# A change to a kernel

A Trainium2 kernel in raw Bass. Each change is traced through the code before it is run; then its result is given, and at the end why.

## The inputs

From the reference program:

~~~python
kernel_name = 'mk_seq_preln_d2_jaxref_r4_d2b7ec'
~~~

The reference program's inputs, by name, type and shape:

~~~text
L0_attn_x: float32 [4, 1024, 256]
L0_attn_wq_c: float32 [256]
L0_attn_wq_b: float32 [256]
L0_attn_wk_c: float32 [256]
L0_attn_wk_b: float32 [256]
L0_attn_wv_c: float32 [256]
L0_attn_wv_b: float32 [256]
L0_attn_wo_c: float32 [256]
L0_attn_wo_b: float32 [256]
L0_ffn_gate_W: float32 [8, 256]
L0_ffn_W_gate: float32 [8, 1024, 256]
L0_ffn_W_up: float32 [8, 1024, 256]
L0_ffn_W_down: float32 [8, 256, 1024]
L1_attn_w_in: float32 [256, 768]
L1_attn_w_gate: float32 [256, 512]
L1_attn_b_gate: float32 [512]
L1_attn_amplitudes: float32 [16, 21]
L1_attn_sharpness: float32 [16, 21]
L1_attn_offsets: float32 [16, 21]
L1_ffn_weight_fp8: float32 [256, 256]
L1_ffn_bias: float32 [256]
L1_ffn_input_scale: float32 [1]
L1_ffn_weight_scale: float32 [1]
~~~

## The kernel

This version passes the check below. Parts that the changes do not touch are left out, as marked.

~~~python
import numpy as np
from contextlib import ExitStack
from itertools import chain
import concourse.bass as bass
from concourse import mybir
FP32 = mybir.dt.float32
BF16 = mybir.dt.bfloat16
FP32R = mybir.dt.float32r
I32 = mybir.dt.int32
ALU = mybir.AluOpType
ACT = mybir.ActivationFunctionType
AX = mybir.AxisListType
P = 128
B, S, D = 4, 1024, 256
N = B * S
NT = N // P
BT = S // P
DC = D // P
H, HD = 16, 16
GH = 4
NG = H // GH
VW = HD + 1
EXPERTS, F = 8, 1024
FC = F // P
LN_EPS = 1e-5
SINKHORN_EPS, SINKHORN_ITERS = 0.05, 20
MOE_TILES = 2 * NT + EXPERTS - 1
SCORE_SCALE = HD ** -0.5
HALF = 512
# ... lines 30 to 32 left out
PAIR = 2
HEAD_ROWS = P // PAIR
# ... lines 35 to 37 left out
FP8_MAX = 448.0
LN_EXP = "natural_log_exp_and_others"
DMA = 16
class Steps:
    def __init__(self, sem):
        self.sem, self.n = sem, 0
    def of(self, instruction):
        instruction.then_inc(self.sem, 1)
        self.n += 1
        return self.n
class Slots:
    def __init__(self, n, order, emptied, base=None):
        self.n, self.order, self.emptied = n, list(order), emptied
        self.at, self.value, count = {}, {}, dict(base or {})
        for i, job in enumerate(self.order):
            count[job[0]] = count.get(job[0], 0) + 1
            self.at[job], self.value[job] = i, count[job[0]]
    def slot(self, job):
        return self.at[job] % self.n
    def wait_empty(self, e, job):
        if self.at[job] >= self.n:
            before = self.order[self.at[job] - self.n]
            e.wait_ge(self.emptied[before[0]], self.value[before])
# ... lines 61 to 63 left out
    def __call__(self, name, shape, dtype=FP32):
# ... lines 65 to 67 left out
class Machine:
    ENGINES = 5
    def __init__(self, nc, ctx):
        self.nc, self.ctx = nc, ctx
        self.keep = Arena(nc)
        self.psum = ctx.enter_context(nc.psum_tensor("psum", [P, 8 * HALF], FP32))[:, :]
# ... lines 74 to 78 left out
    def sem(self, name):
        return self.ctx.enter_context(self.nc.semaphore(name))
    def wide(self, slot):
        return self.psum[:, slot * S:(slot + 1) * S]
# ... lines 83 to 86 left out
def across(row, parts):
    return bass.AP(tensor=row.tensor, offset=row.offset, ap=[[0, parts], *[list(x) for x in row.ap]])
def widen(ap, n):
    return bass.AP(tensor=ap.tensor, offset=ap.offset, ap=[*[list(a) for a in ap.ap], [0, n]])
def repeat(ap, n):
    a = [list(x) for x in ap.ap]
    return bass.AP(tensor=ap.tensor, offset=ap.offset, ap=[a[0], [0, n], *a[1:]])
# ... lines 94 to 98 left out
    for _ in program:
# ... lines 100 to 102 left out
        sb = m.keep
# ... lines 104 to 106 left out
        m.ones = sb("ones", [P, P])
        m.head_ones = sb("head_ones", [P, P // HD], BF16)
        m.ones16 = sb("ones16", [P, P // HD], BF16)
        m.before = sb("before", [P, P])
# ... lines 111 to 132 left out
        self.stats, self.mv = sb(name + "stats", [P, BT, 6]), sb(name + "mv", [P, BT, 2])
        self.v, self.y, self.t = (sb(name + x, [P, BT]) for x in "vyt")
    def moments(self, e, x):
        steps = self.m.dve
# ... lines 137 to 144 left out
        steps = self.m.act
# ... lines 146 to 149 left out
    def rows(self, e, n, x, xn, normed, factor=None):
        steps = self.m.dve
# ... lines 152 to 169 left out
        sem = m.sem
        self.var_ready, self.root_ready = sem("p_var_ready"), sem("p_root_ready")
        self.w_in = sem("p_w_in")
        self.x_in = [sem(f"p_x_in{i}") for i in range(2)]
# ... lines 174 to 178 left out
        self.normed, self.turn_full, self.turned = sem("p_normed"), sem("p_turn_full"), sem("p_turned")
        self.qk_full, self.high, self.squared = sem("p_qk_full"), sem("p_high"), sem("p_squared")
        self.low = sem("p_low")
# ... lines 182 to 184 left out
    UNITS = 2 * DC
# ... lines 186 to 188 left out
    def prepare(self, sb, weights, biases, parts, x_dram, combine=None):
# ... lines 190 to 196 left out
        self.split = [sb(n + f"part{i}", [P, 2, S]) for i in range(PARTS)]
        self.square = sb(n + "square", [P, 2, S], BF16)
        self.norm.allocate(sb, n)
        self.src = x_dram.rearrange("(b t p) d -> b p t d", p=P, t=BT)
# ... lines 201 to 204 left out
        order = [("turn", 0, c) for c in range(DC)]
# ... lines 206 to 214 left out
        self.ring = Slots(4, order, {"turn": self.s.turned, "qk": self.s.low, "norm": self.s.norm_out,
                                     "v": self.s.v_out}, {k: layer * n for k, n in done.items()})
# ... lines 217 to 302 left out
        n, job = self.unit(b, u), ("norm", b, u)
        ps = self.m.wide(self.ring.slot(job))[0:P // HD, :]
# ... lines 305 to 412 left out
        ps = self.m.wide(self.ring.slot(("norm", b, u)))[0:P // HD, :]
# ... lines 414 to 420 left out
        sem = m.sem
# ... lines 422 to 424 left out
        m, s, steps = self.m, self.m.bound, self.m.dve
# ... lines 426 to 461 left out
        s, steps = self.m.bound, self.m.act
# ... lines 463 to 471 left out
        sem = m.sem
        self.m, self.om, self.la = m, om, la
        self.sb = sb = Arena(m.nc)
        self.wo, self.bo = sb("wo", [P, DC, D]), sb("bo", [P, D])
        self.gate = sb("gate", [P, DC, EXPERTS])
        self.x, self.x1, self.xn1 = (sb(f"c_{name}", [P, BT, D]) for name in ("x", "x1", "xn1"))
        self.omT, self.xnT = (sb(f"c_{name}", [P, DC, S]) for name in ("omT", "xnT"))
# ... lines 479 to 484 left out
        self.w_in, self.x_in, self.x_biased = sem("c_w_in"), sem("c_x_in"), sem("c_x_biased")
        self.om_full, self.om_out = sem("c_om_full"), sem("c_om_out")
        self.wo_full, self.wo_out = sem("c_wo_full"), sem("c_wo_out")
        self.normed = sem("c_normed")
# ... lines 489 to 493 left out
        for dst, src in ((self.wo[:, :, :], self.t["wo"].rearrange("(c p) n -> p c n", p=P)),
                         (self.bo[:, :], across(self.t["bo"], P)),
                         (self.gate[:, :, :], self.t["gate"].rearrange("(c p) n -> p c n", p=P))):
# ... lines 497 to 516 left out
        kind, b = job[0], job[1]
        if kind not in self.IN_PSUM:
            return
        ps = self.m.wide(slots.slot(job))
# ... lines 521 to 552 left out
        kind, b = job[0], job[1]
        ps = self.m.wide(slots.slot(job)) if kind in self.IN_PSUM else None
# ... lines 555 to 595 left out
        self.src = parts.rearrange("o i b (h d) t -> o i b d h t", d=HD)
# ... lines 597 to 608 left out
        for op, slots, dst in ((0, Q_SLOTS, self.qa), (1, K_SLOTS, self.ka)):
# ... lines 610 to 617 left out
class Attention:
# ... lines 619 to 623 left out
    def __init__(self, m, layer, v, qk, tables, om, order, close=None):
        self.v, self.qk = v, qk
        sem, n = m.sem, f"a{layer}_"
        self.m, self.layer, self.tables, self.om, self.order, self.close = m, layer, tables, om, order, close
# ... lines 628 to 651 left out
        for at in range(len(self.order)):
# ... lines 653 to 680 left out
        self.ring = Slots(3, [w for w in work if w[0] in in_psum], emptied)
# ... lines 682 to 691 left out
        self.bias = [table]
# ... lines 693 to 703 left out
        for at in range(2):
# ... lines 705 to 732 left out
        for pieces, arrived in ((self.FIRST, self.first_in[n % 2]), (self.OTHERS, self.others_in[n % 2])):
# ... lines 734 to 769 left out
    def score_pe(self, e, w):
        _, at, half, kt = w
        s, pair = at % 2, int(w[0] == "score1")
        ps = self.m.wide(self.ring.slot(w))
# ... lines 774 to 777 left out
        for side in range(PAIR):
            rows = self.qk.rows(side)
            mm = e.matmul(ps[:, side * HALF:(side + 1) * HALF],
# ... lines 781 to 801 left out
    def act(self, e):
        for w in self.work:
            if w[0] == "score0":
                n = self.eighth(*w[1:])
                probs = self.probs_of(n, 0)
                if self.tables is None:
                    e.wait_ge(self.scored, PAIR * n + 1)
                    self.wait_probs(e, n)
                    e.activation(probs, self.m.wide(self.ring.slot(w)), ACT.Exp,
                                 scale=SCORE_SCALE).then_inc(self.exped[0], 1)
# ... lines 812 to 814 left out
            elif w[0] == "score1":
# ... lines 816 to 821 left out
                e.activation(self.probs_of(n, 1), self.m.wide(self.ring.slot(w)), ACT.Exp,
                             scale=SCORE_SCALE).then_inc(self.exped[1], 1)
# ... lines 824 to 844 left out
    def shift_rows(self, e):
        e.wait_ge(self.qk.made, 2 * PAIR * (self.layer + 1))
        for s in range(2):
            for side in range(PAIR):
                at = side * HEAD_ROWS
                row = self.qk.qa[at:at + 1, s, :, :].rearrange("p i (n c) -> p (i n) c", c=P).bitcast(FP32R)
                e.tensor_scalar(row, repeat(self.m.ones[at:at + 1, :], PAIR * BT), self.m.shift[at:at + 1, 0:1], None,
                                ALU.mult).then_inc(self.shifted, 1)
    def dve(self, e):
        steps = self.m.dve
        self.shift_rows(e)
        for w in self.work:
            if w[0] == "score0" and self.tables is not None:
# ... lines 858 to 864 left out
                e.scalar_tensor_tensor(
                    out=self.probs_of(n, 0).rearrange("p (h q) -> p h q", h=PAIR),
                    in0=self.m.wide(self.ring.slot(w)).rearrange("p (h q) -> p h q", h=PAIR), scalar=SCORE_SCALE,
                    in1=self.bias_of(*w[1:], slice(0, PAIR)), op0=ALU.mult, op1=ALU.add).then_inc(self.biased[0], 1)
            elif w[0] == "score1" and self.tables is not None:
# ... lines 870 to 872 left out
                e.scalar_tensor_tensor(
                    out=third, in0=self.bias_of(*w[1:], slice(PAIR, PAIR + 1)).rearrange("p h q -> p (h q)"),
                    scalar=1.0 / SCORE_SCALE, in1=third, op0=ALU.mult, op1=ALU.add).then_inc(self.biased[1], 1)
# ... lines 876 to 913 left out
class SlowAttention:
    def __init__(self, m, layer, v, qk, tables, om, order, fast):
        self.v, self.qk, self.fast = v, qk, fast
        self.m, self.layer, self.tables, self.om, self.order = m, layer, tables, om, order
# ... lines 918 to 923 left out
        self.DVE = PAIR + GH * BT * (1 + self.biased) + self.biased + 2 + GH * BT * self.biased + 3
# ... lines 925 to 932 left out
            self.bias, self.mirrored = (sb(n + x, [P, GH, self.TW]) for x in ("bias", "mirrored"))
    def maxima_ready(self, at):
        return self.DVE * at + PAIR + GH * BT * (1 + self.biased) + self.biased + 2
    def sync(self, e):
        e.wait_ge(self.qk.loaded[1], DMA * self.qk.DMAS)
        for at, (g, b) in enumerate(self.order):
# ... lines 939 to 941 left out
            if self.tables is not None:
                for i in range(GH):
                    for which, dst in enumerate((self.bias, self.mirrored)):
                        row = self.tables[which, g * GH + i, :]
# ... lines 946 to 948 left out
            for part in range(PARTS):
                for i in range(GH):
                    row = (i % PAIR) * HEAD_ROWS + part
                    e.dma_start(self.qk.qa[row:row + 1, 0, i // PAIR, :],
                                self.rmp[i * BT:(i + 1) * BT, part, :]).then_inc(self.loaded, DMA)
    def wait_loaded(self, e, at, maxima):
        e.wait_ge(self.loaded, DMA * (at * self.DMAS + self.qk.DMAS + self.TABLES + (PARTS * GH if maxima else 0)))
    def scores(self, e, i, kt, keys_first):
        left, right = (self.qk.ka, self.qk.qa) if keys_first else (self.qk.qa, self.qk.ka)
        rows = self.qk.rows(i % PAIR)
        for j in range(S // HALF):
            mm = e.matmul(self.m.wide(0)[:, j * HALF:(j + 1) * HALF],
                          left[rows, 0, i // PAIR, kt * P:(kt + 1) * P].bitcast(FP32R),
                          right[rows, 0, i // PAIR, j * HALF:(j + 1) * HALF].bitcast(FP32R), start=True, stop=True)
        mm.then_inc(self.by_pe, 1)
    def pe(self, e):
        O = self.m.wide(3)
        for at, (g, b) in enumerate(self.order):
# ... lines 967 to 996 left out
    def dve(self, e):
        ps = self.m.wide(0)
        e.wait_ge(self.qk.made, 2 * PAIR * (self.layer + 1))
        for at, (g, b) in enumerate(self.order):
# ... lines 1001 to 1007 left out
            for k in range(GH * BT):
                i, t = k // BT, k % BT
                e.wait_ge(self.by_pe, pe + k + 1)
                if self.biased:
                    row = self.mirrored[:, i, P * t:P * t + S][:, ::-1]
                    e.scalar_tensor_tensor(out=ps, in0=ps, scalar=SCORE_SCALE, in1=row, op0=ALU.mult,
                                           op1=ALU.add).then_inc(self.by_dve, 1)
# ... lines 1015 to 1029 left out
            e.tensor_tensor(self.rmp[:, 1, :].bitcast(FP32R), turned, self.rmp[:, 0, :],
                            ALU.subtract).then_inc(self.by_dve, 1)
            n += 2
            if self.biased:
                for k in range(GH * BT):
                    kt, i = k // GH, k % GH
                    e.wait_ge(self.by_pe, pe + 3 * k + 1)
                    row = self.bias[:, i, P * kt:P * kt + S][:, ::-1]
                    e.scalar_tensor_tensor(out=self.probs[:, :], in0=ps, scalar=SCORE_SCALE, in1=row,
                                           op0=ALU.mult, op1=ALU.add).then_inc(self.by_dve, 1)
# ... lines 1040 to 1042 left out
            e.tensor_copy(self.o_sb[:, :], self.m.wide(3)).then_inc(self.by_dve, 1)
# ... lines 1044 to 1051 left out
    def act(self, e):
        e.preload_act_table_set(LN_EXP)
        for at in range(len(self.order)):
            pe = self.PE * at + GH * BT + 1
            dve = self.maxima_ready(at)
            for k in range(GH * BT):
# ... lines 1058 to 1060 left out
                else:
                    e.wait_ge(self.by_pe, pe + 3 * k + 1)
                    e.activation(self.probs[:, :], self.m.wide(0), ACT.Exp,
                                 scale=SCORE_SCALE).then_inc(self.by_act, 1)
# ... lines 1065 to 1068 left out
        self.ring = Slots(3, [j for j in self.jobs if j[0] in FirstClose.IN_PSUM], close.emptied)
# ... lines 1070 to 1085 left out
class BiasTables:
    TERMS, GROUPS, W = 21, 3, 2 * S
    R = H * TERMS // GROUPS
    MATMULS = W // HALF * GROUPS
    def __init__(self, m, t, tables, table_range):
        sem = m.sem
# ... lines 1092 to 1097 left out
    def allocate(self, sb):
        R, W, G = self.R, self.W, self.GROUPS
# ... lines 1100 to 1112 left out
        steps, G, R = self.m.pool, self.GROUPS, self.R
# ... lines 1114 to 1123 left out
    def dve(self, e):
        steps, W = self.m.dve, self.W
# ... lines 1126 to 1139 left out
        for _ in range(self.MATMULS):
# ... lines 1141 to 1143 left out
        e.tensor_copy(self.table[:, :], self.m.psum[0:H, W:2 * W]).then_inc(self.table_made, 1)
        e.wait_ge(self.table_made, 1)
        e.tensor_copy(self.mirror[:, 0:L], self.table[:, 0:L][:, ::-1])
        e.tensor_copy(self.mirror[:, L:W], self.table[:, L:W]).then_inc(self.table_made, 1)
# ... lines 1148 to 1165 left out
    def pe(self, e):
        for _ in range(self.GROUPS):
# ... lines 1168 to 1170 left out
        for j in range(self.W // HALF):
            for g in range(self.GROUPS):
                mm = e.matmul(self.m.psum[0:H, self.W + j * HALF:self.W + (j + 1) * HALF], self.mask[:, g, :],
                              self.d[:, g, j * HALF:(j + 1) * HALF], start=(g == 0), stop=(g == self.GROUPS - 1))
                if (j + 1) * HALF == self.W and g == self.GROUPS - 1:
                    mm.then_inc(self.summed, 1)
# ... lines 1177 to 1185 left out
class Sinkhorn:
    def __init__(self, m, la, pi):
        sem = m.sem
# ... lines 1189 to 1199 left out
    def dve(self, e, beside):
        steps, la, E = self.m.dve, self.la[:, :, :], EXPERTS
# ... lines 1202 to 1207 left out
        e.tensor_tensor(la, la, widen(self.mx[:, :], E), ALU.subtract).then_inc(self.for_act, 1)
# ... lines 1209 to 1220 left out
        e.tensor_tensor(la, la, repeat(self.ps_m, NT), ALU.subtract).then_inc(self.for_act, 1)
# ... lines 1222 to 1224 left out
        e.tensor_tensor(la, la, repeat(self.cl[:, :], NT), ALU.subtract).then_inc(self.for_act, 1)
        for n in range(1, SINKHORN_ITERS):
# ... lines 1227 to 1239 left out
            e.tensor_tensor(la, la, repeat(self.cl[:, :], NT), ALU.subtract).then_inc(self.for_act, 1)
# ... lines 1241 to 1261 left out
    def pe(self, e, beside):
# ... lines 1263 to 1267 left out
        e.matmul(self.ps_m, self.m.ones[0:EXPERTS, :], self.dg[:, :], start=True, stop=True).then_inc(self.by_pe, 1)
        for n in range(SINKHORN_ITERS):
            e.wait_ge(self.for_pe, n + 3)
            e.matmul(self.ps_s, self.m.ones[:, :], self.cs[:, :], start=True, stop=True).then_inc(self.by_pe, 1)
# ... lines 1272 to 1281 left out
DOWN_AT = 2 * DC * F
PIECES = ((0, DC * F), (DC * F, DOWN_AT), (DOWN_AT, WIDE))
class Weights:
# ... lines 1285 to 1290 left out
        self.raw, self.low, self.high = (sb(f"e_w_{name}", [P, W_BUFS, WIDE]) for name in ("raw", "low", "high"))
# ... lines 1292 to 1298 left out
    def act(self, e):
        for i, (a, b) in enumerate(PIECES):
            e.wait_ge(self.first_in[i], DMA)
            e.activation(self.high[:, 1, a:b].bitcast(FP32R), self.raw[:, 1, a:b],
                         ACT.Copy).then_inc(self.first_high, 1)
class Route:
    HOT = 8
    def __init__(self, m, pi, slots, tokens, places, plan, planned):
        sem = m.sem
# ... lines 1308 to 1312 left out
        self.T = m.psum[:, 2 * HALF:2 * HALF + MOE_TILES]
# ... lines 1314 to 1322 left out
        self.prod, self.row = sb("r_prod", [P, NT, E]), sb("r_row", [P, 2, NT])
# ... lines 1324 to 1368 left out
    def running_sum(self, e, cur, buffers, n, ready):
        steps, at, step, a = self.m.dve, 0, 1, ready
        while step < n:
            dst = buffers[at]
# ... lines 1373 to 1375 left out
            cur, at, step = dst, 1 - at, 2 * step
        return cur, a
    def dve(self, e):
        steps, E, J = self.m.dve, EXPERTS, MOE_TILES
# ... lines 1380 to 1394 left out
        e.tensor_tensor(self.both[:, :, :], self.pick[0][:, :, :], self.pick[1][:, :, :],
                        ALU.add).then_inc(self.chosen, 1)
# ... lines 1397 to 1439 left out
        for least in range(W_BUFS * (E // W_BUFS), 0, -W_BUFS):
# ... lines 1441 to 1447 left out
        for i, src in enumerate((ex, *(self.ahead[:, k, :] for k in range(AHEAD)), new[:, :], cur, other)):
            row = e.tensor_copy(self.plan[0:1, i, :], src)
        row.then_inc(self.planned, 1)
# ... lines 1451 to 1468 left out
class Experts:
    def __init__(self, m, tokens, places, plan, weights, rows_dram, y_dram):
        sem = m.sem
# ... lines 1472 to 1477 left out
        self.gated, self.silu, self.upped, self.hidden = (sem(f"e_{x}") for x in
# ... lines 1479 to 1495 left out
    def sync(self, e):
        def fetch(buf, row, j, sem):
# ... lines 1498 to 1529 left out
    def pool(self, e):
        def low_part(j, flag, is_set, high):
            e.wait_ge(self.high_ready, high)
            buf = bass.ds(self.planned(e, OTHER_BUFFER, j), 1)
            is_new = self.planned(e, IS_NEW, flag)
            with e.If(is_new > 0 if is_set else is_new < 1):
                e.tensor_tensor(self.w.low[:, buf, :].bitcast(FP32R), self.w.raw[:, buf, :], self.w.high[:, buf, :],
                                ALU.subtract)
# ... lines 1538 to 1551 left out
    def act(self, e):
        def high_part(j, a, b, got, value, flag=None, is_set=True):
            buf = bass.ds(self.planned(e, OTHER_BUFFER, j), 1)
            is_new = self.planned(e, IS_NEW, j if flag is None else flag)
            with e.If(is_new > 0 if is_set else is_new < 1):
                e.wait_ge(got, value)
                e.activation(self.w.high[:, buf, a:b].bitcast(FP32R), self.w.raw[:, buf, a:b], ACT.Copy)
            return e.drain()
        def move_y(j):
# ... lines 1561 to 1564 left out
            e.activation(self.y[:, o, :], self.Y, ACT.Copy).then_inc(self.y_moved, 1)
        def split_hidden(j):
# ... lines 1567 to 1569 left out
            e.activation(self.hT[:, 0, :, :].rearrange("p f n -> p (f n)").bitcast(FP32R), self.HT,
                         ACT.Copy).then_inc(self.h_high, 1)
        for j in range(MOE_TILES):
            if j in (1, 2):
                high_part(0, 0, WIDE, self.second_in, DMA, flag=1, is_set=(j == 1)).then_inc(self.high_ready, 1)
            e.wait_ge(self.gated, j + 1)
# ... lines 1576 to 1587 left out
    def dve(self, e):
        def split_rows(j):
            o = j % 2
            high, low = (self.xT[:, o, i, :, :].rearrange("p c n -> p (c n)") for i in range(2))
# ... lines 1592 to 1594 left out
            a = self.m.dve.of(e.tensor_copy(high.bitcast(FP32R), self.XT))
            e.wait_ge(self.m.dve.sem, a)
            e.tensor_tensor(low.bitcast(FP32R), self.XT, high, ALU.subtract).then_inc(self.x_low, 1)
        def rest_of_hidden(j):
            high, low = (self.hT[:, i, :, :].rearrange("p f n -> p (f n)") for i in range(2))
# ... lines 1600 to 1602 left out
            e.tensor_tensor(low.bitcast(FP32R), self.HT, high, ALU.subtract).then_inc(self.h_low, 1)
        split_rows(0)
        for i, (a, b) in enumerate(PIECES):
            e.wait_ge(self.w.first_high, i + 1)
            e.tensor_tensor(self.w.low[:, 1, a:b].bitcast(FP32R), self.w.raw[:, 1, a:b], self.w.high[:, 1, a:b],
                            ALU.subtract).then_inc(self.first_low, 1)
# ... lines 1609 to 1619 left out
    def pe(self, e):
# ... lines 1621 to 1625 left out
        def wait_for_weights(j):
            usual = None if j == 1 else "second" if j == 2 else j - 2
            with e.If(buffer_of(j) != buffer_of(j - 1)):
                if usual is None:
# ... lines 1630 to 1634 left out
        def product(j, out, left, at, n, start, stop):
            for i, (part, w) in enumerate(((0, self.w.high), (0, self.w.low), (1, self.w.high))):
                moving = w[:, bass.ds(buffer_of(j), 1), at:at + n].rearrange("p a n -> p (a n)")
                mm = e.matmul(out, left[part].bitcast(FP32R), moving.bitcast(FP32R), start=start and i == 0,
                              stop=stop and i == 2)
            return mm
        def up_product(j, which):
# ... lines 1642 to 1647 left out
            for half in range(F // HALF):
                for c in range(DC):
                    mm = product(j, self.GU[:, which, half * HALF:(half + 1) * HALF],
                                 (self.xT[:, o, 0, c, :], self.xT[:, o, 1, c, :]),
                                 (which * DC + c) * F + half * HALF, HALF, c == 0, c == DC - 1)
            mm.then_inc(self.upped if which else self.gated, 1)
# ... lines 1654 to 1668 left out
        def down(j):
            e.wait_ge(self.h_low, j + 1)
            e.wait_ge(self.first_low, 3)
            if j:
                e.wait_ge(self.y_moved, j)
            for f in range(FC):
                mm = product(j, self.Y, (self.hT[:, 0, f, :], self.hT[:, 1, f, :]), DOWN_AT + f * D, D, f == 0,
                             f == FC - 1)
            mm.then_inc(self.downed, 1)
        turn_rows(0)
        for j in range(MOE_TILES):
            if j >= 1:
                wait_for_weights(j)
            up_product(j, 0)
            if j >= 1:
                turn_hidden(j - 1)
            up_product(j, 1)
            if j + 1 < MOE_TILES:
                turn_rows(j + 1)
            if j >= 1:
                down(j - 1)
        turn_hidden(MOE_TILES - 1)
        down(MOE_TILES - 1)
class SecondClose:
# ... lines 1693 to 1701 stand in the diff
        self.x2_src = x2_dram.rearrange("(u t p) d -> u p t d", p=P, t=self.TILES)
# ... lines 1703 to 1766 stand in the diff
        e.wait_ge(steps.sem, a)
        a = steps.of(e.tensor_copy(self.w8_high[:, :, :].bitcast(FP32R), self.w8[:, :, :]))
        yield
        e.wait_ge(steps.sem, a)
# ... lines 1771 to 1785 stand in the diff
                        self.x2_src[a:z, :, :, :].rearrange("u p t d -> p u t d")).then_inc(self.x_in[i], DMA)
        for u in range(self.UNITS):
            e.wait_ge(self.added, u + 1)
# ... lines 1789 to 1807 stand in the diff
        self.ring.wait_empty(e, job)
        for c in range(DC):
            for t in range(self.TILES):
# ... lines 1811 to 1877 stand in the diff
            e.wait_ge(self.out_full, u - 1)
        e.activation(self.xqT[:, u % 2, :, :].rearrange("p c n -> p (c n)").bitcast(FP32R),
# ... lines 1880 to 1918 stand in the diff
        for t in range(T):
            e.wait_ge(steps.sem, a - T + 1 + t)
            aggregate = e.bn_aggr(self.mv[:, s, t, :], self.stats[:, t, :])
# ... lines 1922 to 1965 stand in the diff
        e.wait_ge(self.measured, u + 1)
# ... lines 1967 to 1985 stand in the diff
        def scratch(name, shape, dtype=FP32):
            return nc.dram_tensor(name, shape, dtype, kind="Internal").ap()
        parts = scratch("qk_parts", [2, PARTS, B, D, S])
        x1_dram, x2_dram = scratch("x1", [N, D]), scratch("x2", [N, D])
        rows, y_dram = scratch("token_rows", [N, D]), scratch("results", [1 + 2 * N + MOE_TILES * P, D])
        tables = scratch("tables", [2, H, 2 * S])
        self.constants = Constants(m)
        m.norms = m.keep("norms", [H // DC, 2, DC * B])
        m.bound = m.keep("bound", [H // DC, 16])
        m.shift = m.keep("shift", [P, 1])
        m.flag = m.keep("flag", [1, 1], I32)
        self.table_range = m.keep("table_range", [1, 2])
        la, pi = m.keep("la", [P, NT, EXPERTS]), m.keep("pi", [P, NT, EXPERTS])
        self.branch_dve, self.branch_act = [m.sem(f"branch_dve{i}") for i in range(2)], m.sem("branch_act")
        signals = ProjectSignals(m)
        first = Arena(nc)
        v = first("v0", [P, NT, H * VW + HD])
        made = m.sem("qk_made")
        self.qk = [QueriesKeys(m, layer, parts, made) for layer in range(2)]
        self.qk[0].allocate(first, 0)
        sb = Arena(nc)
# ... lines 2007 to 2009 left out
        om = first("om0", [P, NT, D])
        self.close = FirstClose(m, om, t, x1_dram, rows, la)
        order = [(g, b) for b in range(B) for g in range(NG)]
        self.fast = [Attention(m, 0, v, self.qk[0], None, om, order, self.close)]
        self.slow = [SlowAttention(m, 0, v, self.qk[0], None, om, order, self.fast[0])]
# ... lines 2015 to 2021 left out
        sb = Arena(nc)
# ... lines 2023 to 2028 left out
        plan = routing("plan", [1, 7, MOE_TILES], I32)
        tokens, places = routing("tokens", [P, MOE_TILES], I32), routing("places", [P, MOE_TILES], I32)
        slots = routing("slots", [P, 2, NT], I32)
# ... lines 2032 to 2041 left out
        om = second("om1", [P, NT, D])
        sb = Arena(nc)
        first_table = Attention.first_table(sb)
        sb.close()
        self.second_close = SecondClose(m, om, t, x2_dram, out_dram)
        self.second_close.allocate_weights(second)
        second("f_rest", [P, (Attention.TABLE_BYTES - self.second_close.WEIGHT_BYTES) // 4])
        v = middle("v1", [P, NT, H * VW + HD])
        self.qk[1].allocate(middle, 1)
        order = [(g, b) for g in range(NG) for b in range(B)]
        self.fast.append(Attention(m, 1, v, self.qk[1], tables, om, order))
        self.slow.append(SlowAttention(m, 1, v, self.qk[1], tables, om, order, self.fast[1]))
        self.fast[1].take_first_table(first_table)
        sb = Arena(nc)
        self.project.append(Project(m, signals, 1, v))
        y_rows = [om[:, k * NT // 2:(k + 1) * NT // 2, :].rearrange("p (s t) d -> p s t d", s=2) for k in range(2)]
# ... lines 2058 to 2098 left out
        steps = m.dve
# ... lines 2100 to 2127 left out
        steps = m.act
# ... lines 2129 to 2222 left out
    program = Program(nc, ctx, t, out_dram)
# ... lines 2224 to 2229 left out
def kernel(**inputs):
# ... lines 2231 to 2247 left out
    w_in = a["L1_attn_w_in"]
# ... lines 2249 to 2264 left out
    for name, value in laid.items():
        value = np.ascontiguousarray(value)
        arrays[f"in_{name}"] = value
        tensors[name] = nc.dram_tensor(f"in_{name}", value.shape, mybir.dt.from_np(value.dtype),
                                       kind="ExternalInput").ap()
# ... lines 2270 to 2274 left out
~~~

## The check

Each version is built for the chip and then run in the instruction-level simulator with its race detector on. The run must end, and the outputs must be finite and agree with the reference within bounds. A version can fail by a data race, a semaphore race, a deadlock, NaN or inf, wrong values, a read of memory that it has not written, or a refusal by the build. The simulator fills memory that was never written with NaN and refuses most reads of bytes that still belong to an earlier tile. The race detector takes semaphore waits and drains, with what follows from them, as order. Queue order serves between TensorE's matmuls and transposes, except in the row-tile case below; on another engine it does not order a compute instruction's write after an earlier compute instruction's read, whatever the distance. It also counts as data races, when nothing orders them, two engines on one PSUM bank and 32-partition quadrant, reads included; two matmuls from different row tiles of one tiling mode into one bank and quadrant; and two Pool instructions in which different Q7 cores both read or both write the same 16 partitions, the cores being counted from each operand's start partition. A wait on an engine's compute instruction covers its earlier compute instructions. Most reads of SBUF or PSUM bytes last written under another tensor's name are refused, padding included.

## Change 1, to the kernel above

~~~diff
--- before.py
+++ after.py
@@ -1693,9 +1693,11 @@
     TILES = 4
     UNITS = NT // TILES
     W = TILES * P
-    BIAS_ROWS, LOW_ROW = 64, 32
-    WEIGHT_BYTES = 4 * (3 * DC * 2 * D + 3 * DC * D + 2 * 2 * D + D + 3)
+    BEHIND = 3
+    LOW_ROW = 32
     LOADS = ((0, 1), (1, 4), (4, UNITS))
+    WEIGHT_BYTES = 4 * (DC * 2 * D + 3 * DC * D + 2 * 3 * D + 4)
+    STEP, LEAST = 1.5 * 2.0 ** 20, 2.0 ** -6
     def __init__(self, m, om, t, x2_dram, out_dram):
         sem = m.sem
         self.m, self.om, self.t = m, om, t
@@ -1703,64 +1705,58 @@
         self.out_dst = out_dram.rearrange("(u t p) d -> u p t d", p=P, t=self.TILES)
         self.w_in, self.x_in, self.out_done = sem("f_w_in"), [sem(f"f_x_in{i}") for i in range(3)], sem("f_out")
         self.split = sem("f_split")
-        self.om_full, self.om_high, self.om_low = sem("f_om_full"), sem("f_om_high"), sem("f_om_low")
+        self.om_full, self.om_moved = sem("f_om_full"), sem("f_om_moved")
         self.gate_full, self.sigmoid, self.gated = sem("f_gate_full"), sem("f_sigmoid"), sem("f_gated")
-        self.residual, self.measured, self.rooted = sem("f_residual"), sem("f_measured"), sem("f_rooted")
-        self.normed, self.x_biased, self.rounded = sem("f_normed"), sem("f_x_biased"), sem("f_rounded")
+        self.measured, self.rooted, self.normed = sem("f_measured"), sem("f_rooted"), sem("f_normed")
+        self.exponents, self.stepped, self.rounded = sem("f_exponents"), sem("f_stepped"), sem("f_rounded")
         self.xq_full, self.xq_moved = sem("f_xq_full"), sem("f_xq_moved")
         self.out_full, self.added = sem("f_out_full"), sem("f_added")
-        order = []
-        for job in self.pe_order():
-            order += [(job[0], job[1], i) for i in range(2)] if job[0] == "gate" else [job]
-        self.ring = Slots(4, order, {"om": self.om_low, "gate": self.gated, "xq": self.xq_moved, "out": self.added})
+        self.ring = Slots(4, self.pe_order(), {"om": self.om_moved, "gate": self.gated, "xq": self.xq_moved,
+                                               "out": self.added})
     def pe_order(self):
         n = self.UNITS
-        yield ("om", 0)
-        yield ("om", 1)
-        for u in range(n + 2):
-            if u < n:
-                yield ("gate", u)
-            if u >= 2:
-                yield ("xq", u - 2)
-                yield ("out", u - 2)
+        order = [("om", 0), ("om", 1)]
+        for u in range(n + self.BEHIND):
+            before = u - self.BEHIND
+            for i, kind in enumerate(("xq", "out")):
+                if u < n:
+                    order.append(("gate", u, i))
+                if before >= 0:
+                    order.append((kind, before))
             if u + 2 < n:
-                yield ("om", u + 2)
+                order.append(("om", u + 2))
+        return order
     def allocate_weights(self, sb):
-        self.wg, self.wg_high, self.wg_low = (sb(f"f_{x}", [P, DC, 2 * D]) for x in ("wg", "wg_high", "wg_low"))
+        self.wg = sb("f_wg", [P, DC, 2 * D])
         self.w8, self.w8_high, self.w8_low = (sb(f"f_{x}", [P, DC, D]) for x in ("w8", "w8_high", "w8_low"))
-        self.bias_raw, self.bias = (sb(f"f_{x}", [self.BIAS_ROWS, 2 * D]) for x in ("bias_raw", "bias"))
-        self.b8, self.sc, self.inv = sb("f_b8", [P, D]), sb("f_sc", [P, 2]), sb("f_inv", [P, 1])
+        self.bias_raw, self.bias = sb("f_bias_raw", [P, 3 * D]), sb("f_bias", [P, 3 * D])
+        self.sc, self.inv, self.least = sb("f_sc", [P, 2]), sb("f_inv", [P, 1]), sb("f_least", [P, 1])
     def allocate(self, sb):
         T, W = self.TILES, self.W
-        self.omT = sb("f_omT", [P, 2, 2, DC, W])
-        self.sg, self.gv = sb("f_sg", [P, 2, 2, D]), sb("f_gv", [P, 2, 2, D])
+        self.omT = sb("f_omT", [P, 2, DC, W])
+        self.sg, self.gv = sb("f_sg", [P, 2, 2, D]), sb("f_gv", [P, 2, D])
         self.x = sb("f_x", [P, self.UNITS, T, D])
         self.stats, self.mv = sb("f_stats", [P, T, 6]), sb("f_mv", [P, 2, T, 2])
         self.rs, self.nb = sb("f_rs", [P, 2, T]), sb("f_nb", [P, 2, T])
         self.power = sb("f_power", [P, T])
-        self.xn, self.step = sb("f_xn", [P, 2, T, D]), sb("f_step", [P, T, D])
+        self.xn, self.step = sb("f_xn", [P, self.BEHIND, T, D]), sb("f_step", [P, 2, T, D])
         self.xqT = sb("f_xqT", [P, 2, DC, W])
     def load_weights(self, e):
         for dst, src in ((self.wg, self.t["w_gate"]), (self.w8, self.t["w8"])):
             e.dma_start(dst[:, :, :], src.rearrange("(c p) n -> p c n", p=P)).then_inc(self.w_in, DMA)
-        for dst, src in ((self.b8, self.t["b8"]), (self.sc, self.t["scales"])):
-            e.dma_start(dst[:, :], across(src, P)).then_inc(self.w_in, DMA)
+        e.dma_start(self.sc[:, :], across(self.t["scales"], P)).then_inc(self.w_in, DMA)
         e.wait_ge(self.split, 1)
         for row in (0, self.LOW_ROW):
-            e.dma_start(self.bias_raw[row:row + 1, :], across(self.t["b_gate"], 1)).then_inc(self.w_in, DMA)
+            for at, src in ((0, self.t["b_gate"]), (2 * D, self.t["b8"])):
+                e.dma_start(self.bias_raw[row:row + 1, at:at + src.shape[0]], across(src, 1)).then_inc(self.w_in, DMA)
+    def wait_weights(self, e):
+        e.wait_ge(self.w_in, 7 * DMA)
     def clear_bias(self, e):
-        e.memset(self.bias_raw[0:self.BIAS_ROWS, :], 0.0).then_inc(self.split, 1)
+        e.memset(self.bias_raw[:, :], 0.0).then_inc(self.split, 1)
     def split_weights(self, e):
         steps = Steps(self.split)
         steps.n = 1
-        e.wait_ge(self.w_in, 6 * DMA)
-        for c in range(DC):
-            a = steps.of(e.tensor_copy(self.wg_high[:, c, :].bitcast(FP32R), self.wg[:, c, :]))
-            yield
-            e.wait_ge(steps.sem, a)
-            steps.of(e.tensor_tensor(self.wg_low[:, c, :].bitcast(FP32R), self.wg[:, c, :], self.wg_high[:, c, :],
-                                     ALU.subtract))
-            yield
+        self.wait_weights(e)
         a = steps.of(e.tensor_scalar(self.w8[:, :, :], self.w8[:, :, :], self.sc[:, 1:2], self.sc[:, 0:1], ALU.mult,
                                      ALU.mult))
         yield
@@ -1771,15 +1767,15 @@
         steps.of(e.tensor_tensor(self.w8_low[:, :, :].bitcast(FP32R), self.w8[:, :, :], self.w8_high[:, :, :],
                                  ALU.subtract))
         yield
-        a = steps.of(e.tensor_copy(self.bias[0:self.BIAS_ROWS, :].bitcast(FP32R),
-                                   self.bias_raw[0:self.BIAS_ROWS, :]))
+        a = steps.of(e.tensor_copy(self.bias[:, :].bitcast(FP32R), self.bias_raw[:, :]))
+        yield
         e.wait_ge(steps.sem, a)
         low = slice(self.LOW_ROW, self.LOW_ROW + 1)
         a = steps.of(e.tensor_tensor(self.bias[low, :].bitcast(FP32R), self.bias_raw[low, :], self.bias[low, :],
                                      ALU.subtract))
         e.wait_ge(steps.sem, a)
     def wait_split(self, e):
-        e.wait_ge(self.split, 2 * DC + 6)
+        e.wait_ge(self.split, 6)
     def sync(self, e):
         for i, (a, z) in enumerate(self.LOADS):
             e.dma_start(self.x[:, a:z, :, :],
@@ -1789,19 +1785,20 @@
             e.dma_start(self.out_dst[u, :, :, :], self.x[:, u, :, :]).then_inc(self.out_done, DMA)
         e.wait_ge(self.out_done, DMA * self.UNITS)
     def pe(self, e):
+        self.wait_weights(e)
         self.wait_split(e)
         for job in self.pe_order():
-            kind, u = job
+            kind, u = job[0], job[1]
             if kind == "om":
                 self.turn(e, job, self.om[:, u * self.TILES:(u + 1) * self.TILES, :], self.om_full)
             elif kind == "gate":
-                e.wait_ge(self.om_low, u + 1)
-                for i in range(2):
-                    self.gate_pe(e, u, i)
+                e.wait_ge(self.om_moved, u + 1)
+                self.gate_pe(e, job)
             elif kind == "xq":
                 e.wait_ge(self.rounded, u + 1)
-                self.turn(e, job, self.xn[:, u % 2, :, :], self.xq_full)
+                self.turn(e, job, self.xn[:, u % self.BEHIND, :, :], self.xq_full)
             else:
+                e.wait_ge(self.xq_moved, u + 1)
                 self.product_pe(e, job)
     def turn(self, e, job, src, full):
         ps = self.m.wide(self.ring.slot(job))
@@ -1811,67 +1808,77 @@
                 tr = e.transpose(ps[:, c * self.W + t * P:c * self.W + (t + 1) * P], src[:, t, c * P:(c + 1) * P],
                                  self.m.ident[:, :])
         tr.then_inc(full, 1)
-    def gate_pe(self, e, u, i):
-        job = ("gate", u, i)
+    def gate_pe(self, e, job):
+        _, u, i = job
         ps = self.m.wide(self.ring.slot(job))
         self.ring.wait_empty(e, job)
         for j in range(2):
             out, t = ps[:, j * HALF:(j + 1) * HALF], 2 * i + j
-            e.matmul(out, self.m.ones[0:self.BIAS_ROWS, :].bitcast(FP32R),
-                     self.bias[0:self.BIAS_ROWS, :].bitcast(FP32R), start=True, stop=False)
+            e.matmul(out, self.m.ones[:, :].bitcast(FP32R), self.bias[:, 0:2 * D].bitcast(FP32R), start=True,
+                     stop=False)
             for k in range(DC):
-                for part, w in ((0, self.wg_high), (0, self.wg_low), (1, self.wg_high)):
-                    mm = e.matmul(out, self.omT[:, u % 2, part, k, t * P:(t + 1) * P].bitcast(FP32R),
-                                  w[:, k, :].bitcast(FP32R), start=False, stop=(k == DC - 1 and part == 1))
+                mm = e.matmul(out, self.omT[:, u % 2, k, t * P:(t + 1) * P], self.wg[:, k, :], start=False,
+                              stop=(k == DC - 1))
         mm.then_inc(self.gate_full, 1)
     def product_pe(self, e, job):
         u = job[1]
         ps = self.m.wide(self.ring.slot(job))
         self.ring.wait_empty(e, job)
-        e.wait_ge(self.xq_moved, u + 1)
         for t in range(self.TILES):
+            out = ps[:, t * D:(t + 1) * D]
+            e.matmul(out, self.m.ones[:, :].bitcast(FP32R), self.bias[:, 2 * D:3 * D].bitcast(FP32R), start=True,
+                     stop=False)
             for k in range(DC):
-                for i, w in enumerate((self.w8_high, self.w8_low)):
-                    mm = e.matmul(ps[:, t * D:(t + 1) * D], self.xqT[:, u % 2, k, t * P:(t + 1) * P].bitcast(FP32R),
-                                  w[:, k, :].bitcast(FP32R), start=(k == 0 and i == 0),
-                                  stop=(k == DC - 1 and i == 1))
+                for w in (self.w8_high, self.w8_low):
+                    mm = e.matmul(out, self.xqT[:, u % 2, k, t * P:(t + 1) * P].bitcast(FP32R),
+                                  w[:, k, :].bitcast(FP32R), start=False, stop=(k == DC - 1 and w is self.w8_low))
         mm.then_inc(self.out_full, 1)
     def act(self, e):
         n = self.UNITS
-        self.high_act(e, 0)
-        for u in range(n + 2):
-            if u + 1 < n:
-                self.high_act(e, u + 1)
+        for u in range(2):
+            self.move_act(e, u)
+        for u in range(n + self.BEHIND):
+            before = u - self.BEHIND
+            if u < n:
+                self.sigmoid_act(e, u, 0)
+            if before >= 0:
+                self.moved_act(e, before)
             if 1 <= u <= n:
                 self.rows_act(e, u - 1)
             if u < n:
-                for i in range(2):
-                    self.sigmoid_act(e, u, i)
-            if u >= 2:
-                self.moved_act(e, u - 2)
-    def high_act(self, e, u):
+                self.sigmoid_act(e, u, 1)
+            if u + 2 < n:
+                self.move_act(e, u + 2)
+            if 1 <= u <= n:
+                self.step_act(e, u - 1)
+    def move_act(self, e, u):
         e.wait_ge(self.om_full, u + 1)
         if u >= 2:
             e.wait_ge(self.gate_full, 2 * (u - 1))
-        e.activation(self.omT[:, u % 2, 0, :, :].rearrange("p c n -> p (c n)").bitcast(FP32R),
-                     self.m.wide(self.ring.slot(("om", u))), ACT.Copy).then_inc(self.om_high, 1)
+        e.activation(self.omT[:, u % 2, :, :].rearrange("p c n -> p (c n)"), self.m.wide(self.ring.slot(("om", u))),
+                     ACT.Copy).then_inc(self.om_moved, 1)
+    def pair(self, u, i, part):
+        return self.m.wide(self.ring.slot(("gate", u, i))).rearrange("p (t n) -> p t n", t=2)[
+            :, :, part * D:(part + 1) * D]
     def sigmoid_act(self, e, u, i):
         n = 2 * u + i
         e.wait_ge(self.gate_full, n + 1)
         if u:
             e.wait_ge(self.gated, n - 1)
-        e.activation(self.sg[:, i, :, :],
-                     self.m.wide(self.ring.slot(("gate", u, i))).rearrange("p (t n) -> p t n", t=2)[:, :, D:2 * D],
-                     ACT.Sigmoid).then_inc(self.sigmoid, 1)
+        e.activation(self.sg[:, i, :, :], self.pair(u, i, 1), ACT.Sigmoid).then_inc(self.sigmoid, 1)
     def rows_act(self, e, u):
         s = u % 2
         e.wait_ge(self.rooted, u + 1)
-        if u >= 2:
-            e.wait_ge(self.xq_full, u - 1)
+        if u >= self.BEHIND:
+            e.wait_ge(self.xq_full, u - self.BEHIND + 1)
         for t in range(self.TILES):
-            row = e.activation(self.xn[:, s, t, :], self.x[:, u, t, :], ACT.Identity, bias=self.nb[:, s, t:t + 1],
-                               scale=self.rs[:, s, t:t + 1])
+            row = e.activation(self.xn[:, u % self.BEHIND, t, :], self.x[:, u, t, :], ACT.Identity,
+                               bias=self.nb[:, s, t:t + 1], scale=self.rs[:, s, t:t + 1])
         row.then_inc(self.normed, 1)
+    def step_act(self, e, u):
+        step = self.step[:, u % 2, :, :]
+        e.wait_ge(self.exponents, u + 1)
+        e.activation(step, step, ACT.Relu, bias=self.least[:, 0:1], scale=self.STEP).then_inc(self.stepped, 1)
     def moved_act(self, e, u):
         e.wait_ge(self.xq_full, u + 1)
         if u >= 2:
@@ -1880,39 +1887,37 @@
                      self.m.wide(self.ring.slot(("xq", u))), ACT.Copy).then_inc(self.xq_moved, 1)
     def dve(self, e):
         n = self.UNITS
-        e.wait_ge(self.w_in, 6 * DMA)
+        self.wait_weights(e)
         e.reciprocal(self.inv[:, :], self.sc[:, 0:1])
-        self.low_dve(e, 0)
-        for u in range(n + 2):
-            rounding = self.round_dve(e, u - 1) if 1 <= u <= n else iter(())
-            if u + 1 < n:
-                self.low_dve(e, u + 1)
-            for i in range(2):
-                if u < n:
-                    self.gate_dve(e, u, i)
-                next(rounding, None)
-            if u >= 2:
-                self.add_dve(e, u - 2)
+        e.memset(self.least[:, :], -self.STEP * self.LEAST)
+        for u in range(n + self.BEHIND):
             if u < n:
+                self.gate_dve(e, u, 0)
+            if 1 <= u <= n:
+                self.exponents_dve(e, u - 1)
+            if u < n:
+                self.gate_dve(e, u, 1)
                 self.measure_dve(e, u)
-    def low_dve(self, e, u):
-        e.wait_ge(self.om_high, u + 1)
-        high, low = (self.omT[:, u % 2, i, :, :].rearrange("p c n -> p (c n)") for i in range(2))
-        e.tensor_tensor(low.bitcast(FP32R), self.m.wide(self.ring.slot(("om", u))), high,
-                        ALU.subtract).then_inc(self.om_low, 1)
+            if u >= self.BEHIND:
+                self.add_dve(e, u - self.BEHIND)
+            if 1 <= u <= n:
+                self.round_dve(e, u - 1)
     def gate_dve(self, e, u, i):
-        n = 2 * u + i
-        e.wait_ge(self.sigmoid, n + 1)
-        if u:
-            e.wait_ge(self.residual, n - 1)
-        e.tensor_tensor(self.gv[:, i, :, :],
-                        self.m.wide(self.ring.slot(("gate", u, i))).rearrange("p (t n) -> p t n", t=2)[:, :, 0:D],
-                        self.sg[:, i, :, :], ALU.mult).then_inc(self.gated, 1)
+        steps, x = self.m.dve, self.x[:, u, 2 * i:2 * i + 2, :]
+        e.wait_ge(self.sigmoid, 2 * u + i + 1)
+        if u + i:
+            e.wait_ge(steps.sem, self.gv_free)
+        e.tensor_tensor(self.gv[:, :, :], self.pair(u, i, 0), self.sg[:, i, :, :], ALU.mult).then_inc(self.gated, 1)
+        if i == 0:
+            for arrived, (a, _) in zip(self.x_in, self.LOADS):
+                if a == u:
+                    e.wait_ge(arrived, DMA)
+        e.wait_ge(self.gated, 2 * u + i + 1)
+        self.gv_free = steps.of(e.tensor_tensor(x, x, self.gv[:, :, :], ALU.add))
     def measure_dve(self, e, u):
         steps, s, T = self.m.dve, u % 2, self.TILES
+        e.wait_ge(steps.sem, self.gv_free)
         for t in range(T):
-            if t % 2 == 0:
-                e.wait_ge(self.residual, 2 * u + t // 2 + 1)
             a = steps.of(e.bn_stats(self.stats[:, t, :], self.x[:, u, t, :]))
         if u >= 2:
             e.wait_ge(self.rooted, u - 1)
@@ -1922,44 +1927,30 @@
             if t < T - 1:
                 steps.of(aggregate)
         aggregate.then_inc(self.measured, 1)
+    def exponents_dve(self, e, u):
+        steps, y = self.m.dve, self.xn[:, u % self.BEHIND, :, :]
+        e.wait_ge(self.normed, u + 1)
+        a = steps.of(e.tensor_scalar(y, y, FP8_MAX, -FP8_MAX, ALU.min, ALU.max))
+        e.wait_ge(steps.sem, a)
+        e.tensor_scalar(self.step[:, u % 2, :, :].bitcast(I32), y.bitcast(I32), 0x7F800000, None,
+                        ALU.bitwise_and).then_inc(self.exponents, 1)
     def round_dve(self, e, u):
         steps = self.m.dve
-        y, step = self.xn[:, u % 2, :, :], self.step[:, :, :]
-        e.wait_ge(self.normed, u + 1)
-        a = steps.of(e.tensor_scalar(y, y, FP8_MAX, -FP8_MAX, ALU.min, ALU.max))
-        e.wait_ge(steps.sem, a)
-        a = steps.of(e.tensor_scalar(step.bitcast(I32), y.bitcast(I32), 0x7F800000, None, ALU.bitwise_and))
-        e.wait_ge(steps.sem, a)
-        a = steps.of(e.tensor_scalar(step, step, 2.0 ** -6, 1.5 * 2.0 ** 20, ALU.max, ALU.mult))
-        yield
-        e.wait_ge(steps.sem, a)
-        a = steps.of(e.tensor_tensor(y, y, step, ALU.add))
-        e.wait_ge(steps.sem, a)
-        e.tensor_tensor(y, y, step, ALU.subtract).then_inc(self.rounded, 1)
+        y, step, least = self.xn[:, u % self.BEHIND, :, :], self.step[:, u % 2, :, :], self.STEP * self.LEAST
+        e.wait_ge(self.stepped, u + 1)
+        a = steps.of(e.scalar_tensor_tensor(out=y, in0=step, scalar=least, in1=y, op0=ALU.add, op1=ALU.add))
+        e.wait_ge(steps.sem, a)
+        e.scalar_tensor_tensor(out=y, in0=y, scalar=-least, in1=step, op0=ALU.add,
+                               op1=ALU.subtract).then_inc(self.rounded, 1)
     def add_dve(self, e, u):
         e.wait_ge(self.out_full, u + 1)
-        e.wait_ge(self.x_biased, u + 1)
         x = self.x[:, u, :, :]
         e.tensor_tensor(x, self.m.wide(self.ring.slot(("out", u))).rearrange("p (t d) -> p t d", d=D), x,
                         ALU.add).then_inc(self.added, 1)
     def pool(self, e):
-        n = self.UNITS
         self.m.pool.of(e.memset(self.power[:, :], -0.5))
-        for u in range(n + 1):
-            if u:
-                self.root_pool(e, u - 1)
-                self.bias_pool(e, u - 1)
-            if u < n:
-                for i in range(2):
-                    self.residual_pool(e, u, i)
-    def residual_pool(self, e, u, i):
-        x = self.x[:, u, 2 * i:2 * i + 2, :]
-        if i == 0:
-            for arrived, (a, _) in zip(self.x_in, self.LOADS):
-                if a == u:
-                    e.wait_ge(arrived, DMA)
-        e.wait_ge(self.gated, 2 * u + i + 1)
-        e.tensor_tensor(x, x, self.gv[:, i, :, :], ALU.add).then_inc(self.residual, 1)
+        for u in range(self.UNITS):
+            self.root_pool(e, u)
     def root_pool(self, e, u):
         steps, s = self.m.pool, u % 2
         rs, nb = self.rs[:, s, :], self.nb[:, s, :]
@@ -1967,19 +1958,14 @@
         if u >= 2:
             e.wait_ge(self.normed, u - 1)
         e.wait_ge(steps.sem, steps.n)
-        a = steps.of(e.tensor_scalar(rs, self.mv[:, s, :, 1], LN_EPS, None, ALU.add))
-        e.wait_ge(steps.sem, a)
-        a = steps.of(e.tensor_tensor(rs, rs, self.power[:, :], ALU.pow))
-        e.wait_ge(steps.sem, a)
-        a = steps.of(e.tensor_scalar(rs, rs, self.inv[:, 0:1], -1.0, ALU.mult, ALU.mult))
-        e.wait_ge(steps.sem, a)
-        a = steps.of(e.tensor_tensor(nb, self.mv[:, s, :, 0], rs, ALU.mult))
-        e.wait_ge(steps.sem, a)
-        e.tensor_scalar(rs, rs, -1.0, None, ALU.mult).then_inc(self.rooted, 1)
-    def bias_pool(self, e, u):
-        x = self.x[:, u, :, :]
-        e.wait_ge(self.normed, u + 1)
-        e.tensor_tensor(x, x, repeat(self.b8[:, :], self.TILES), ALU.add).then_inc(self.x_biased, 1)
+        a = steps.of(e.tensor_scalar(nb, self.mv[:, s, :, 1], LN_EPS, None, ALU.add))
+        e.wait_ge(steps.sem, a)
+        a = steps.of(e.tensor_tensor(rs, nb, self.power[:, :], ALU.pow))
+        e.wait_ge(steps.sem, a)
+        a = steps.of(e.tensor_scalar(rs, rs, self.inv[:, 0:1], None, ALU.mult))
+        e.wait_ge(steps.sem, a)
+        e.scalar_tensor_tensor(out=nb, in0=self.mv[:, s, :, 0], scalar=-1.0, in1=rs, op0=ALU.mult,
+                               op1=ALU.mult).then_inc(self.rooted, 1)
 class Program:
     def __init__(self, nc, ctx, t, out_dram):
         m = self.m = Machine(nc, ctx)
~~~

### Trace

1. Hunks in the diff's order.
- Constants: `BEHIND = 3`, a new `WEIGHT_BYTES`, `STEP`, `LEAST`; `BIAS_ROWS` goes.
- Semaphores: `om_moved`, `exponents`, `stepped` come; `om_high`, `om_low`, `residual`, `x_biased` go. The four-slot ring takes its order from a new `pe_order`.
- Buffers: `wg` is no longer split; `bias_raw` and `bias` become [128, 768]; `least` is new; `omT` and `gv` shrink; `xn` has 3 slots, `step` 2.
- Weights: 7 loads on `w_in`, fewer split steps, bias rows 0 and 32 over all partitions.
- PE: fp32 gate product, b8 by matmul. ACT: `move_act`, `step_act`. DVE: residual add, rounding in two parts. Pool: only `root_pool`.

2. Space. Allocated weights are 1024 + 3·512 + 2·768 + 2 + 1 + 1 = 4100 words, 16400 bytes; the constant gives 4·(1024 + 1536 + 1536 + 4), the same. `f_rest` fills the remainder. In `allocate`, omT loses 8192 bytes, gv 2048; xn and step gain 4096 each. The net is 2048 bytes less, so space closes.

3. Weight counts. wg, w8 and sc are 3 DMAs; two rows times two sources are 4; the wait is `7 * DMA`. The row loads follow `e.wait_ge(self.split, 1)`, so `w_in` at 112 also orders the memset. Split values: memset 1, w8 scale 2, high 3, low 4, bias copy 5, low row 6; `wait_split` asks 6. The old 2·DC + 6 = 10 had four wg steps, which confirms the middle lines that the diff leaves out. The generator has fewer yields than before, so a consumer that finished the old one finishes this one. The consumer itself is left out.

4. Bias values. Row 0 holds the rounded bias, row 32 the remainder, all others the rounded zero of the full memset, written by `self.bias[:, :].bitcast(FP32R)`. A ones product over 128 rows gives high + low. Are all of `ones` written? `Sinkhorn.pe` reads `self.m.ones[:, :]` whole; its maker is left out. b8 sits at columns 512 to 767, unscaled, as the old Pool add had it.

5. PSUM groups. In `product_pe` two 256-column groups share one bank, and the second has `start=True`. The Trainium skill's PSUM page says that this clears bits and not data; the first group has already ended, so its sums stay. The gate group opens with an FP32R matmul and adds fp32 matmuls with `start=False`, one bank per j. Output width is 512 fp32, one bank.

6. PE order with 8 units: om0 om1 g00 g01 om2 g10 g11 om3 g20 g21 om4 g30 xq0 g31 out0 om5 g40 xq1 g41 out1 om6, and so on. Slots: om0..g01 take 0 to 3; om2 takes 0 after `om_moved` 1; g10 takes 1 after `om_moved` 2; g11 takes 2 after `gated` 1. Middle: g30 is index 11, slot 3, after om3; xq0 slot 0 after `gated` 5; out0 slot 2 after `om_moved` 5; g41 index 18 slot 2 after `added` 1. Last: xq7 index 38 slot 2 after `xq_moved` 6; out7 slot 3 after `added` 6.

7. Can these cycle?
- Trip 1: ACT runs sig10, rows0, sig11, move3, step0; DVE runs gate10, exponents0, gate11, measure1, round0. rows0 needs root0, from measure0 of trip 0. sig11 needs g11, after `gated` 1. move3 needs om3, after `gated` 2. step0 needs exponents0, which needs only rows0. round0 then has `stepped` 1.
- Trip 3: sig30 needs g30 (`om_moved` 4, from trip 1). moved0 needs xq0: `rounded` 1 and `gated` 5, both earlier. sig31 needs `gated` 6. move5 needs om5 behind out0, which needs `xq_moved` 1 and `om_moved` 5, both earlier on ACT, and `gated` 7. add0 then has out0.
- Trip 4: g41 needs `added` 1 from DVE trip 3. rows3 needs `xq_full` 1.
- Trip 7: g70 sits behind out3 (`om_moved` 8, `xq_moved` 4); xq4 needs `rounded` 5; all earlier.
- Tail: trip 8 has moved5 (`gated` 15, `rounded` 6), rows7, step7 against exponents7, add5, round7; trips 9 and 10 drain xq6 and xq7.
No wait points ahead of its producer.

8. Does a gate bank meet two readers? ACT reads the right half, then DVE waits `self.sigmoid` at 2u+i+1 before reading the left. PE refills after `gated`, which follows both. om and xq have ACT alone, out has DVE alone. Bank conflicts close.

9. Does the single `gv` race? Each write after the first waits `self.gv_free`, the count of the previous add; the add waits its own `gated` value. `x` is loaded before units 0, 1 and 4 by the `x_in` waits, and units 2, 3, 5 to 7 lie under those loads. `measure_dve` waits `gv_free`, which covers both halves and the previous `bn_aggr`'s read of `stats`.

10. Does `step[u % 2]` get overwritten while round(u-2) reads it on DVE? exponents(u) waits `normed` u+1; rows(u) waits `rooted` u+1; root(u) waits `measured` u+1, from measure(u), issued after round(u-2). A wait covers earlier instructions of that engine, so this is ordered. `step_act` follows `exponents`; round follows `stepped`.

11. `xn` slots: rows(3) waits `xq_full` 1, the read of unit 0; rows(7) waits 5, unit 4. round's write of `y` follows the mask's read through `exponents` and `stepped`, and its second operation waits `a`. add_dve writes `x[u]` after rows(u) read it, through `stepped` and queue waits on DVE; bn_stats reads are covered by `measured` in the same chain.

12. Rounding values. Relu gives S·max(step, 2^-6) - 24576 with S = 1.5·2^20. Adding 24576 restores M = 1.5·2^(20+e), exact. y + M rounds to 2^(e-3), the fp8 step. M + r - 24576 lies on that grid below 2^(21+e), so it is exact; subtracting `step` leaves r. A zero input gives step 0, hence e = -6. `least` is memset by DVE before `exponents` is raised, so ACT reads written bytes. The Trainium skill's ScalarE page lists relu as present in every set.

13. Pool root: nb = var + eps, rs = nb^-0.5, rs·inv, then nb = -mean·rs; each but the last pair boundary has a `steps` wait, and `rooted` sits on the last. The sign agrees with the removed sequence. `mv` is reused after `rooted` u-1, which now follows its last read. `scalar_tensor_tensor` on Pool is new here: SBUF fp32 operands, no PSUM, same start partition. The Trainium skill does not list it for or against, so a small doubt remains.

14. Other new reads: PE reads `wg` after `wait_weights`; `inv` reaches Pool through `measured`; omT is rewritten after `gate_full` 2(u-1), both gates of u-2; `sg[i]` after `gated` n-1; xqT after `out_full` u-1. References to removed names in left-out Program lines cannot be checked.

15. Weighing: no fault found. The riskiest access is the DVE rewrite of `step[u % 2]`, closed by `e.wait_ge(self.normed, u + 1)` through root and measure. Residual doubts are the Pool instruction's legality and unprinted callers. The forecast is a pass.

Verdict before the run: it passes the check (chance of passing: 83 in 100).

### Result

The version was refused by the build.

~~~text
ValueError: I-57924: Engine Pool is invalid for TensorScalarPtr instruction. Must be DVE. A scalar_tensor_tensor runs only on the Vector engine (DVE), and the compiler refuses the program. Use nc.vector.scalar_tensor_tensor
  line 2214, in build_program: block.gpsimd(program.gpsimd)
  line 2178, in gpsimd: self.second_close.pool(e)
  line 1953, in pool: self.root_pool(e, u)
  line 1967, in root_pool: e.scalar_tensor_tensor(out=nb, in0=self.mv[:, s, :, 0], scalar=-1.0, in1=rs, op0=ALU.mult,
~~~

## Trying a fix

The build refuses a TensorScalarPtr instruction on Engine Pool and names line 1967, the `e.scalar_tensor_tensor(out=nb, ...)` in `root_pool`, reached from `self.second_close.pool(e)`. Change 1 put it there to form nb = -mean·rs in one instruction. The removed sequence used only `tensor_scalar` and `tensor_tensor` on Pool. Step 13 left this legality open as a small doubt. A repair that keeps the work on Pool has to supply the same product and sign with those two forms, and keep `rooted` on the last instruction. The product goes into `nb` as a counted step, and after a wait `nb` is negated in place. Moving the work to DVE would alter the engine order that the change set up. The other printed `scalar_tensor_tensor` calls are in DVE methods.

~~~diff
--- before.py
+++ after.py
@@ -1965,6 +1965,7 @@
         a = steps.of(e.tensor_scalar(rs, rs, self.inv[:, 0:1], None, ALU.mult))
         e.wait_ge(steps.sem, a)
-        e.scalar_tensor_tensor(out=nb, in0=self.mv[:, s, :, 0], scalar=-1.0, in1=rs, op0=ALU.mult,
-                               op1=ALU.mult).then_inc(self.rooted, 1)
+        a = steps.of(e.tensor_tensor(nb, self.mv[:, s, :, 0], rs, ALU.mult))
+        e.wait_ge(steps.sem, a)
+        e.tensor_scalar(nb, nb, -1.0, None, ALU.mult).then_inc(self.rooted, 1)
 class Program:
     def __init__(self, nc, ctx, t, out_dram):
~~~

Both replacement forms stood on Pool before the change, so the refusal should go. The counted wait orders the product before its negation, and `rooted` still follows the last read of `mv` and the last write of `nb`. `Steps` counts the added instruction itself, and no buffer is added. The remaining risk is a fault that the early refusal hid, in the new FP32R and fp32 accumulation, the rounding or an unprinted caller; it is moderate. Chance of passing: 84 in 100.

The patched version failed with a data race.

~~~text
RaceCondition: Serialization hazard (Pool instruction with Q7 core 2 reading SBUF partitions 32-47 then Pool instruction with Q7 core 0 reading SBUF partitions 32-47): the earlier instruction is Pool instruction #442 and engine Pool is only synchronized with Pool instructions through #440 when the current instruction issues; two Q7 cores both reading, or both writing, the same 16 SBUF partitions at the same time can corrupt data and hang the Pool engine (seen on trn2 hardware). Make the Pool engine wait for the earlier instruction's completion before it issues the current one.
Earlier instruction:
I-57846 :  PL TensorTensor wait:S[a1_exped1]>=234 out=[dt.float32@A1f_probs_set+3584:[[8192, 128], [1, 512]]] in=[dt.float32@A1f_probs_set+3584:[[8192, 128], [1, 512]], dt.float32@A1f_bias1_set+6399:[[7680, 128], [-1, 512]]] op=AluOpType.mult  update:S[a1_multiplied]++1
Current instruction:
[cut]
~~~

### A second try, on top of the first

The first try's build refusal is gone; a race that it hid now shows. The printed earlier instruction, a Pool TensorTensor updating `a1_multiplied`, covers 128 partitions, so core 2 reads 32-47. The current instruction is cut, but core 0 reading 32-47 needs an operand that starts at partition 32. `split_weights` has one: `bias_raw[low, :]`, with `LOW_ROW = 32`. It likely runs on Pool between attention multiplies. Change 1 put a `yield` after the bias copy. The multiply #442 can then be issued before `e.wait_ge(steps.sem, a)`, which covers only the copy and what precedes it, while synchronization reaches only #440. The repair must leave no Pool instruction between copy and wait. Removing this `yield` restores that; the final wait already separates the low row from later work.

~~~diff
--- before.py
+++ after.py
@@ -1769,5 +1769,4 @@
         yield
         a = steps.of(e.tensor_copy(self.bias[:, :].bitcast(FP32R), self.bias_raw[:, :]))
-        yield
         e.wait_ge(steps.sem, a)
         low = slice(self.LOW_ROW, self.LOW_ROW + 1)
~~~

With copy, wait and subtraction in one piece, the wait on `a` covers the copy and every Pool instruction before it, so core 0 meets no unfinished read of partitions 32-47. The `split` values stay 5 and 6. There is one yield fewer; the kernel before the change had more yields and none at this place, so the left-out consumer should still finish the generator. Races later in `SecondClose` may still be hidden, a moderate risk. Chance of passing: 84 in 100.

The patched version passed the check.

The patched version passed, though it was not run on a chip. The pass bears out both cures together; the first try's run also shows the refusal gone by itself. That `split_weights` runs on Pool among the attention multiplies rests on left-out lines, and that the cut current instruction is the low-row subtraction was inferred; the pass agrees with both. The second try's "must leave no Pool instruction between copy and wait" is stricter than the rule: a wait that also covered the multiply, placed before the subtraction, would serve too. Given up are the fused product in `root_pool`, at one more instruction, and the pause after the bias copy. No other printed place needs mending.

## Why change 1 failed

Two rules decide the case. The first is the message's: an engine accepts an instruction only if it has that form, whatever the operands. Before the change, `root_pool` used forms that Pool has.

The second is the check's rule on Q7 cores, a hazard that the message reports as seen on trn2 hardware. Cores are counted from each operand's start partition, so two Pool instructions with different starts can put different cores on the same 16 partitions, and Pool's queue order does not separate them. Where both read or both write those partitions, the later one needs a wait or an explicit drain that covers the earlier one. A wait on a step covers the compute instructions that Pool issued up to that step, and nothing issued after it. Before the change the bias copy, its wait and the low-row subtraction stood together, so nothing could slip in behind the copy. The added pause opened that gap, though the low row's data dependency stayed in order.

On a chip. The build refuses this version, so no program exists and nothing reaches a chip.

The trace in hindsight. Step 13 reached the right line, noted that "`scalar_tensor_tensor` on Pool is new here", and checked memory space, dtype and start partition, but not whether the engine has the instruction. It left "a small doubt", which step 15 weighed into a pass.

The printed code gave a strong hint. Every other `scalar_tensor_tensor` shown sits in a `dve` method or a helper named `_dve`, and the removed `root_pool` spent separate `tensor_scalar` and `tensor_tensor` instructions on the same arithmetic. The Trainium skill's VectorE page names `scalar_tensor_tensor` among the instructions whose start partitions are compared. That is a hint about the engine; the restriction itself comes from the message.

Step 3 missed the second fault. It counted the yields as a total, "fewer yields than before", and did not ask where each one stands. The diff adds one directly between the bias copy and `e.wait_ge(steps.sem, a)`, ahead of an operand that starts at `LOW_ROW`, partition 32. Asking what else the engine may issue at that pause would have raised the doubt, even with the consumer left out.

Step 13's wording "each but the last pair boundary has a `steps` wait" is also wrong: all three boundaries between the four instructions had one.

To carry over. When a change fuses arithmetic into one instruction on Pool, check that Pool has that instruction at all, apart from whether its operands are legal: a `scalar_tensor_tensor` is accepted only on DVE. When it adds a `yield` to interleaved Pool work, check what may be issued between a step and its wait, above all before an operand that starts at another partition.
